# Transformer block: causal grouped-query attention, then routed and shared experts

A Trainium2 kernel in raw Bass, and a series of changes to it. Each change is traced through the code, then its result is given.

The kernel loops over four batches of eight 128-token tiles: layer norm, the QKV projection, rotary embedding, and fp16 high and low parts of q and k stacked so that one matmul gives accurate scores. A first pass of score matmuls fills PSUM banks 0, 1 and 7, and the Vector engine reduces each unit to row maxima in `rmax`. A second pass forms transposed scores, the Scalar engine takes exponentials, Pool zeroes the future keys of diagonal tiles, and a matmul with `v_ones` gives outputs and row sums together. Routing, expert and closing normalisation phases follow. Semaphores order the engines; `plan_attention` fixes the attention order of the Tensor, Scalar and Pool queues on the host, while the Vector queue walks `EARLY` and then `STREAM`.

## The inputs

The reference program's inputs, by name, type and shape:

~~~text
L0_attn_x: float32 [4, 1024, 512]
L0_attn_Wq: float32 [512, 512]
L0_attn_Wk: float32 [512, 128]
L0_attn_Wv: float32 [512, 128]
L0_attn_Wo: float32 [512, 512]
L0_ffn_gate_w: float32 [64, 512]
L0_ffn_gate_up_proj: float32 [64, 512, 384]
L0_ffn_down_proj: float32 [64, 192, 512]
L0_ffn_shared_gate_w: float32 [384, 512]
L0_ffn_shared_up_w: float32 [384, 512]
L0_ffn_shared_down_w: float32 [512, 384]
~~~

## The kernel

This version passes the check below. Parts that the changes do not touch are left out, as marked.

~~~python
import numpy as np
import concourse.bass as bass
from concourse import mybir
from contextlib import ExitStack
NB, S, D = 4, 1024, 512
H, KVH, HD = 32, 8, 16
REP = H // KVH
P = 128
TT = S // P
NT = NB * TT
DC = D // P
NROT = H + KVH
NQK = NROT * HD
NQKV = NQK + KVH * HD
E, TOPK, CAP = 64, 6, 128
I, SI = 192, 384
IH = I // 2
SIC = SI // P
ROW = D + E + 1
TOKCOL = D + E
T = NB * S
EPS = 1e-5
NEG = -3.0e38
SROWS = 3 * HD
BROWS = SROWS + 2
ROWT = 64
HALF = 512
QPH = HALF // P
ONE = 2.0 ** 15
LEAST = 2.0 ** -100
SCALE_BITS = float(256 << 23)
UNSCALE = HD ** -0.5 / 16.0
def score_units():
    first, second = [], []
    for half, out in ((0, first), (1, second)):
        for kh in range(half + 1):
            for q in range(QPH * half, QPH * (half + 1)):
                w = min(HALF, (q + 1) * P - HALF * kh)
                if 2 * w <= HALF:
                    out += [(half, q, kh, w, (parity, parity + 2)) for parity in range(2)]
                else:
                    out += [(half, q, kh, w, (h,)) for h in range(REP)]
    return first, second
FIRST, SECOND = score_units()
UNITS = FIRST + SECOND
NU = len(UNITS)
NU0 = len(FIRST)
PUNITS = [(qh, kt, max(0, kt * P - qh * HALF)) for qh in range(2) for kt in range(QPH * (qh + 1))]
NP = len(PUNITS)
HALF1 = QPH
DIAG = [kt * P >= qh * HALF for qh, kt, _ in PUNITS]
NDIAG = sum(DIAG)
SLOTS = 4
BANKS = (0, 1, 7)
LAST_Q = TT - 1
# ... lines 56 to 68 left out
def stream_items():
    items = [("u", 0, u) for q in range(LAST_Q - 1, TT) for u in range(NU) if UNITS[u][1] == q]
    for g in range(KVH):
        follow = [("u", g + 1, u) for u in range(NU)] if g + 1 < KVH else []
        if follow:
            follow.insert(NU0 + 10, ("t0", g + 1))
        follow.insert(min(4, len(follow)) if g else 0, ("t1", g))
        items += follow
    return items
STACK_BANK = [4 + j % 2 for j in range(3 * (TT - 1))] + [6] * 3
EARLIER = []
EARLY = early_plan()
STREAM = stream_items()
BANK_OF, BEFORE, RANK = {}, {}, {}
# ... lines 83 to 93 left out
PER_BATCH = len(RANK)
def plan_attention():
    LAT, DRAIN, ROWS = 0.06, 0.17, 2.1
    FAR = 1e9
# ... lines 98 to 114 left out
    def before(key):
        g, i = key[0], key[1]
        return (g, i - 1) if i else (g - 1, NP - 1)
    def act_choices():
        out = []
        for j, at in turned.items():
            if j not in stacked:
                out.append((max(now["act"], at + LAT), 0, ("stack", j)))
        if expq and expq[0] in st:
            g, i, p = expq[0]
            at = st[expq[0]] + LAT
            n = NP * g + i - SLOTS
            if n >= 0 and p == 0:
                at = max(at, pv.get((n // NP, n % NP), FAR) + LAT)
            out.append((max(now["act"], at), 3, ("exp",) + expq[0]))
        if rawq:
            last = (rawq[0][0], HALF1 - 1 if rawq[0][1] == 0 else NP - 1)
            if last in pv:
                out.append((max(now["act"], pv[last] + LAT), 2, ("raw",) + rawq[0]))
        for item, at in moved.items():
            if item not in freed:
                out.append((max(now["act"], at + LAT), 1, ("max", item)))
        return [c for c in out if c[0] < FAR]
    def pool_choices():
        out = []
        if maskq and maskq[0] + (1,) in ex:
            out.append((max(now["pool"], ex[maskq[0] + (1,)] + LAT), 0, ("mask",) + maskq[0]))
        if finq:
            g, half = finq[0]
            unit = ("u", g, NU0 - 1 if half == 0 else NU - 1)
            if unit in red:
                out.append((max(now["pool"], red[unit] + LAT), 1, ("fin",) + finq[0]))
        if vq and (vq[0] - 2, NP - 1) in pv:
            out.append((max(now["pool"], pv[vq[0] - 2, NP - 1] + LAT), 2, ("v", vq[0])))
        return out
    def follow():
        while True:
            if redq and redq[0] in scored:
                item = redq.pop(0)
                w, heads = UNITS[item[2]][3:]
                now["dve"] = red[item] = max(now["dve"], scored[item] + LAT) + 0.065 + len(heads) * w / 960 + (0.065 * (len(heads) - 1) if UNITS[item[2]][1] // QPH == UNITS[item[2]][2] else 0)
                if item[2] == NU - 1:
                    now["dve"] = red[item] = now["dve"] + 0.3
                continue
            choices = act_choices()
            if choices:
                at, _, what = min(choices)
                act.append(what)
                if what[0] == "exp":
                    expq.pop(0)
                    now["act"] = ex[what[1:]] = at + 0.172 + 2 * (HALF - PUNITS[what[2]][2]) / 1200
                elif what[0] == "raw":
                    rawq.pop(0)
                    now["act"] = copied[what[1:]] = at + 0.6
                elif what[0] == "stack":
                    now["act"] = stacked[what[1]] = at + 1.02
                else:
                    now["act"] = freed[what[1]] = at + 0.27
                    rows[what[1]] = now["act"] + ROWS
                continue
            choices = pool_choices()
            if choices:
                at, _, what = min(choices)
                pool.append(what)
                if what[0] == "mask":
                    maskq.pop(0)
                    now["pool"] = mask[what[1:]] = at + 0.64
                elif what[0] == "fin":
                    finq.pop(0)
                    now["pool"] = at + 0.9
# ... lines 185 to 190 left out
    def bank_free(item):
        occupant = held[BANK_OF[item]]
        if occupant is None:
            return 0.0
        return (red if occupant[0] == "u" else freed).get(occupant, FAR) + LAT
    def can_score(item):
        if UNITS[item[2]][1] < LAST_Q or item[1] > 0:
            return 0.0
        return stacked.get(2, FAR) + LAT
    while stq or pvq or ring or stackq:
# ... lines 201 to 214 left out
        if stq:
            g, i, p = stq[0]
            at = now["pe"]
            if g or i:
                at = max(at, ex.get(before(stq[0]) + (p,), FAR) + LAT)
            if p == 0 and i in (0, HALF1):
                at = max(at, rows.get(("t1" if i else "t0", g), FAR) + LAT)
            choices.append((at, 3, "st"))
        if pvq:
            g, i = pvq[0]
            at = max(now["pe"], ex.get((g, i, 1), FAR) + LAT)
            if DIAG[i]:
                at = max(at, mask.get((g, i), FAR) + LAT)
            if i == 0:
                at = max(at, vcopy.get(g, FAR) + LAT)
                at = max(at, copied.get((g - 1, 1), FAR) + LAT if g else stacked.get(2, FAR) + LAT)
            if i == HALF1:
                at = max(at, copied.get((g, 0), FAR) + LAT)
            choices.append((at, 4, "pv"))
        at, _, what = min(choices)
        if what == "stack":
            j = stackq.pop(0)
            now["pe"] = at + 0.61
            turned[j] = now["pe"] + DRAIN
            pe.append(("stack", j))
        elif what == "st":
            key = stq.pop(0)
            now["pe"] = at + (HALF - PUNITS[key[1]][2]) / 2400 + 0.006
            st[key] = now["pe"] + DRAIN
            pe.append(("st",) + key)
        elif what == "pv":
            key = pvq.pop(0)
            now["pe"] = at + 0.18 + (HALF - PUNITS[key[1]][2]) / 600 + 0.01
            pv[key] = now["pe"] + DRAIN
            pe.append(("pv",) + key)
        else:
            items = tuple(ring.pop(0) for _ in range(1))
            if what == "max":
                now["pe"] = at + 0.06
                moved[items[0]] = now["pe"] + DRAIN
            else:
                half, q, kh, w, heads = UNITS[items[0][2]]
                now["pe"] = at + len(heads) * (w / 2400 + 0.004)
            for item in items:
                scored[item] = now["pe"] + DRAIN
                held[BANK_OF[item]] = item
            pe.append(("ring", items))
    follow()
    return pe, act, pool
PE_ORDER, ACT_ORDER, POOL_ORDER = plan_attention()
def program(nc, x, w_qkv, w_o, gate_w, w_gu, w_dn, sh_gu, sh_dn, rope_c, rope_s, out, x1_d, acc_d, acc2_d, disp_d):
    f32, bf16, f16 = mybir.dt.float32, mybir.dt.bfloat16, mybir.dt.float16
    i32, u32 = mybir.dt.int32, mybir.dt.uint32
    ALU, AX, ACT = mybir.AluOpType, mybir.AxisListType.X, mybir.ActivationFunctionType
    ctx = ExitStack()
    with ctx:
        def sb(name, shape, dt, where=ctx):
            return where.enter_context(nc.sbuf_tensor(name, shape, dt))
        def sem(name):
            return ctx.enter_context(nc.semaphore(name))
        id_f = sb("id_f", [P, P], f32)
        minus_half = sb("minus_half", [P, TT], f32)
        id_h = sb("id_h", [P, P], f16)
        ps = ctx.enter_context(nc.psum_tensor("ps", [P, 8, 512], f32))
        psh = [ps[:, k, :].bitcast(f16) for k in range(8)]
        att = ExitStack()
        wqkv_sb = sb("wqkv_sb", [P, DC, NQKV], f32, att)
        wo_sb = sb("wo_sb", [P, DC, D], f32, att)
        gw_sb = sb("gw_sb", [P, DC, E], f32, att)
        shgu_sb = sb("shgu_sb", [P, DC, 2 * SI], f32, att)
        shdn_sb = sb("shdn_sb", [P, SIC, D], f32, att)
        ropec_sb = sb("ropec_sb", [P, TT, HD], f32, att)
        ropes_sb = sb("ropes_sb", [P, TT, HD], f32, att)
        future = sb("future", [P, HALF], f32, att)
        wmax = sb("wmax", [P, 2], f32, att)
        wtop = sb("wtop", [2, 1], f32, att)
        wdiag = sb("wdiag", [2, 2], f32, att)
        wpow = sb("wpow", [P, 2], f32, att)
        wscale = sb("wscale", [P, 2], f32, att)
        unscale = sb("unscale", [P, 1], f32, att)
        stk_q = [sb(f"stk_q{k}", [P, H, 4, HD], f16, att) for k in range(2)]
        stk_k = [sb(f"stk_k{k}", [P, KVH, 2, 4, HD], f16, att) for k in range(2)]
        before = sb("before", [P, P], bf16, att)
        ones_b = sb("ones_b", [P, P], bf16, att)
        iota_e = sb("iota_e", [P, E], f32, att)
        blank = sb("blank", [P, ROW], f32, att)
        tok = sb("tok", [P, 1], f32, att)
        kT = sb("kT", [P, KVH, S], f16, att)
        v_all = sb("v_all", [P, TT, KVH, HD], f32, att)
        v_ones = [sb(f"v_ones{k}", [P, TT, 32], f32, att) for k in range(2)]
        raw = sb("raw", [P, KVH, S], f32, att)
        rmax = sb("rmax", [P, 48], f32, att)
        nm = sb("nm", [P, 16], f32, att)
# ... lines 308 to 318 left out
        qa = ExitStack()
        qT = sb("qT", [P, 2, H // 2, HALF], f16, qa)
        wa = ExitStack()
        xT = [sb(f"xT{k}", [P, DC, P], f32, wa) for k in range(2)]
# ... lines 323 to 326 left out
        wa = ExitStack()
        pr = [sb(f"pr{k}", [P, REP, HALF], f32, wa) for k in range(SLOTS)]
        wa.close()
        qa.close()
# ... lines 331 to 373 left out
        XT = NT // (E // 4)
        ex.close()
        fi = ExitStack()
        FT = 2
        FB = 6
# ... lines 379 to 431 left out
        ENGINES, PHASES = 5, 2
        def wait_apart(eng, s, value):
            eng.wait_ge(s, value)
            eng.sem_inc(waits_passed, 1)
        def end_phase(eng, b, phase):
            eng.drain().then_inc(phase_end, 1)
            wait_apart(eng, phase_end, (b * PHASES + phase + 1) * ENGINES)
        def end_late_phase(eng, k):
            eng.drain().then_inc(phase_end, 1)
            eng.wait_ge(phase_end, (NB * PHASES + k + 1) * ENGINES)
# ... lines 442 to 447 left out
        def _(sp):
# ... lines 449 to 453 left out
            def load_x(b, t):
                sp.dma_start(xin[t % 2][:], x_t[bass.ds(TT * b + t, 1)].squeeze(0)).then_inc(x_in[t % 2], 16)
            with sp.Fori(0, NB) as b:
# ... lines 457 to 459 left out
                def rows(g, half):
                    gg = KVH * b + g
                    sp.wait_ge(maxT_copied, 2 * gg + half + 1)
                    for part in range(2):
                        for parity in range(2):
                            row = ROWT * parity + SROWS + part
                            sp.dma_start(qT[row:row + 1, half, bass.ds(2 * g, 2), :],
                                         mT[half][16 * part + 8 * parity:16 * part + 8 * parity + 8, :]).then_inc(max_rows[half], 16)
                rows(0, 0)
                blank_rows = disp_d.rearrange("(g e p) c -> g p e c", g=KVH, p=P)
                def clear(g):
                    sp.dma_start(acc2_t[bass.ds(TT * b + g, 1)].squeeze(0), blank[:, 0:D]).then_inc(acc_blank, 16)
                    with sp.If(b < 1):
                        sp.dma_start(blank_rows[bass.ds(g, 1)].squeeze(0),
                                     blank[:].unsqueeze(1).broadcast_to((P, E // KVH, ROW))).then_inc(disp_blank, 16)
# ... lines 475 to 504 left out
            def load_weights(e, k):
                sp.dma_start(gu_sb[k][:], w_gu[bass.ds(e, 1)].squeeze(0)).then_inc(ew_in[k], 16)
                sp.dma_start(dn_sb[k][:], w_dn[bass.ds(e, 1)].squeeze(0)).then_inc(ew_in[k], 16)
            def load_rows(e, k):
                sp.dma_start(gx[k][:], disp_d[bass.ds(CAP * e, CAP)]).then_inc(gx_in[k], 16)
            def load_x1(i):
                sp.dma_start(x1_all[:, bass.ds(XT * i, XT), :],
                             x1_t[bass.ds(XT * i, XT)].rearrange("n p d -> p n d")).then_inc(x1_back, 16)
# ... lines 513 to 528 left out
            def load_f(j, k):
                sp.dma_start(fy[k][:], acc_f[j]).then_inc(f_in[k], 16)
                sp.dma_start(fz[k][:], acc2_f[j]).then_inc(f_in[k], 16)
# ... lines 532 to 542 left out
        def _(pe):
# ... lines 544 to 547 left out
            pe.matmul(ps[:, 7, 0:2], v_ones[0][0:2, 0:4, :].rearrange("p t c -> p (t c)"), wdiag[:],
                      start=True, stop=True).then_inc(wmax_spread, 1)
            pe.wait_ge(scale_ready, 1)
            XTB = 6
            def bank2(k):
                return ps[:, 2 * k:2 * k + 2, :].rearrange("p a n -> p (a n)")
            with pe.Fori(0, NB) as b:
                def x_transpose(t):
                    n = TT * b + t
                    pe.wait_ge(xn_ready, n + 1)
                    if t >= 1:
                        pe.wait_ge(xt_copied, n)
                    for c in range(DC):
                        last = pe.transpose(ps[:, XTB, c * P:(c + 1) * P], xn[t % 2][:, c * P:(c + 1) * P], id_f[:])
                    last.then_inc(xt_done, 1)
# ... lines 563 to 574 left out
                def stack_transpose(t, j):
# ... lines 576 to 578 left out
                    if t == TT - 1:
                        pe.wait_ge(stack_copied, 3 * n + j)
                    elif 3 * t + j >= 2:
                        pe.wait_ge(stack_copied, 3 * n + j - 1)
                    bank = psh[STACK_BANK[3 * t + j]]
                    for i in range(8):
                        if j < 2:
                            src = stk_q[t % 2][:, 16 * j + 2 * i:16 * j + 2 * i + 2, :, :].rearrange("p h k d -> p (h k d)")
                        else:
                            src = stk_k[t % 2][:, i, :, :, :].rearrange("p r k d -> p (r k d)")
                        last = pe.transpose(bank[:, i * P:(i + 1) * P], src, id_h[:])
                    last.then_inc(stack_done, 1)
                def free_bank(item):
                    held = BEFORE[item]
                    if held is None:
                        if BANK_OF[item] < 2:
                            pe.wait_ge(qkv_read, TT * b + TT - 1)
                    elif held[0] == "u":
                        pe.wait_ge(sc_reduced, PER_BATCH * b + RANK[held] + 1)
                    else:
                        pe.wait_ge(maxT_copied, 2 * (KVH * b + held[1]) + (held[0] == "t1") + 1)
                def score_units(items):
                    for item in items:
                        half, q, kh, w, heads = UNITS[item[2]]
                        for k, h in enumerate(heads):
                            r = ROWT * (h % 2)
                            last = pe.matmul(ps[:, BANK_OF[item], k * w:(k + 1) * w],
                                             qT[r:r + SROWS, half, 2 * item[1] + h // 2, q % QPH * P:(q % QPH + 1) * P],
                                             kT[r:r + SROWS, item[1], kh * HALF:kh * HALF + w], start=True, stop=True)
                        last.then_inc(sc_done, 1)
                def max_transpose(item, bank):
                    half = int(item[0] == "t1")
                    pe.wait_ge(max_ready, 2 * (KVH * b + item[1]) + half + 1)
                    pe.transpose(psh[bank][0:32, 0:P], mb[half][:], id_h[:]).then_inc(maxT_done, 1)
                def ring(items):
                    for item in items:
                        free_bank(item)
                        if item[0] == "u" and item[1] == 0:
                            pe.wait_ge(stack_copied, 3 * (TT * b + UNITS[item[2]][1] + 1))
                    if items[0][0] == "u":
                        score_units(items)
                    else:
                        max_transpose(items[0], BANK_OF[items[0]])
                x_transpose(0)
                for s in range(TT + 1):
                    early = [item for step, item in EARLY if step == s]
                    for c in range(DC):
                        if s < TT:
                            qkv_chunk(s, c)
                        if s >= 2 and c < 3:
                            stack_transpose(s - 2, c)
                        if early and (c >= 1 or s == TT):
                            ring([early.pop(0)])
                    if s + 1 < TT:
# ... lines 633 to 684 left out
                for s in range(TT + 3):
# ... lines 686 to 716 left out
                    if 0 <= t < TT:
                        pe.wait_ge(pick_ready, TT * b + t + 1)
                        pe.matmul(ps[:, 6, E:2 * E], before[:], pick[:], start=True, stop=False)
                        pe.matmul(ps[:, 6, E:2 * E], ones_b[:], taken[:], start=False, stop=True).then_inc(pos_done, 1)
                    t = s - 1
                    if 0 <= t < TT:
# ... lines 723 to 771 left out
            end_late_phase(pe, 0)
            def expert(i, k, skip_first=False, last_one=False):
                e = 4 * i + k
                gu = ps[:, 1 + k % 2, 0:2 * I]
                def half_gate_up(c0):
                    for c in range(c0, c0 + 2):
                        last = pe.matmul(gu, gxT[k % 2][:, c, :], gu_sb[k][:, c, :], start=c == 0, stop=c == DC - 1)
                    return last
# ... lines 780 to 794 left out
            def hidden_transpose(e, k2):
                pe.wait_ge(eh_ready, e + 1)
                for c in range(2):
                    last = pe.transpose(ps[0:IH, 3, c * P:(c + 1) * P], eh[k2][:, c * IH:(c + 1) * IH], id_f[:])
                last.then_inc(eht_done, 1)
            def down(e, k):
                pe.wait_ge(ehT_copied, e + 1)
                if not (isinstance(e, int) and e < 2):
                    pe.wait_ge(eo_ready, e - 1)
                for c in range(2):
                    last = pe.matmul(ps[:, 4 + k % 2, :], ehT[k % 2][:, c, :], dn_sb[k][:, c, :], start=c == 0, stop=c == 1)
                last.then_inc(edn_done, 1)
# ... lines 807 to 822 left out
        def _(act):
# ... lines 824 to 834 left out
            with act.Fori(0, NB) as b:
                def copy_xT(t):
                    act.wait_ge(xt_done, TT * b + t + 1)
                    act.activation(xT[t % 2][:].rearrange("p c j -> p (c j)"), ps[:, 6, :], ACT.Copy).then_inc(xt_copied, 1)
                def copy_stack(t, j):
                    n = TT * b + t
                    act.wait_ge(stack_done, 3 * n + j + 1)
                    src = psh[STACK_BANK[3 * t + j]].rearrange("p (h j) -> p h j", j=P)
                    dst = (qT[:, t // QPH, 8 * j:8 * j + 8, t % QPH * P:(t % QPH + 1) * P] if j < 2 else kT[:, :, t * P:(t + 1) * P])
                    act.activation(dst, src, ACT.Copy).then_inc(stack_copied, 1)
                def highs(t):
                    n = TT * b + t
                    k = t % 2
                    act.wait_ge(rot_ready, n + 1)
                    if t >= 2:
                        act.wait_ge(stack_done, 3 * (n - 1))
                    act.activation(stk_q[k][:, :, 0:3:2, :],
                                   rot[k][:, 0:H, :].unsqueeze(2).broadcast_to((P, H, 2, HD)), ACT.Copy)
                    act.activation(stk_k[k][:].rearrange("p g r k d -> p (g r) (k d)")[:, :, 0:2 * HD],
                                   rot[k][:, H:NROT, :].unsqueeze(2).broadcast_to((P, KVH, 4, HD)),
                                   ACT.Copy).then_inc(high_ready, 1)
                def copy_maxT(item):
                    half = int(item[0] == "t1")
                    act.wait_ge(maxT_done, 2 * (KVH * b + item[1]) + half + 1)
                    act.activation(mT[half][:], psh[BANK_OF[item]][0:32, 0:P], ACT.Copy).then_inc(maxT_copied, 1)
                copy_xT(0)
                for s in range(TT + 1):
# ... lines 862 to 883 left out
                def copy_outputs(g, half):
                    gg = KVH * b + g
                    act.wait_ge(pv_done, NP * gg + (HALF1 if half == 0 else NP))
                    act.activation(raw[:, g, half * HALF:(half + 1) * HALF],
                                   ps[:, 6, :], ACT.Copy).then_inc(pv_copied, 1)
                def exponentials(g, i, pair):
                    gg = KVH * b + g
                    c0 = PUNITS[i][2]
                    act.wait_ge(st_done, 2 * NP * gg + 2 * i + pair + 1)
                    if pair == 0 and NP * g + i >= SLOTS:
                        act.wait_ge(pv_done, NP * gg + i - SLOTS + 1)
                    act.activation(pr[i % SLOTS][:, 2 * pair:2 * pair + 2, 0:HALF - c0],
                                   ps[:, 2 + 2 * pair:4 + 2 * pair, 0:HALF - c0], ACT.Exp,
                                   scale=factor).then_inc(exp_done, 1)
# ... lines 898 to 945 left out
            def copy_rowsT(e, k):
                act.wait_ge(gxt_done, e + 1)
                act.activation(gxT[k % 2][:].rearrange("p c j -> p (c j)"), ps[:, 0, :], ACT.Copy).then_inc(gxT_copied, 1)
            def expert(e, k, skip_first=False, last_one=False):
                if not last_one:
                    copy_rowsT(e + 1, k + 1)
                if not skip_first:
                    hiddenT(e - 1, k - 1)
                act.wait_ge(egu_done, e + 1)
                if not skip_first:
                    act.wait_ge(eh_ready, e)
                act.activation(esg[:], ps[:, 1 + k % 2, 0:I], ACT.Silu).then_inc(esg_ready, 1)
            def hiddenT(e, k):
                act.wait_ge(eht_done, e + 1)
                act.activation(ehT[k % 2][:].rearrange("p c j -> p (c j)"), ps[0:IH, 3, 0:2 * P], ACT.Copy).then_inc(ehT_copied, 1)
# ... lines 961 to 972 left out
        def _(dve):
# ... lines 974 to 978 left out
            def stats(b, t):
                n = TT * b + t
                k = t % 2
                dve.wait_ge(x_in[k], 16 * ((TT // 2) * b + t // 2 + 1))
                dve.bn_stats(st6[:, k, :], xin[k][:])
                dve.drain()
                dve.bn_aggr(mv[:, k, :], st6[:, k, :])
                dve.drain()
                dve.tensor_scalar(vr[:, k:k + 1], mv[:, k, 1:2], EPS, None, ALU.add).then_inc(var_ready, 1)
            def normalise(b, t):
                n = TT * b + t
                k = t % 2
                dve.wait_ge(rstd_ready, n + 1)
                if t >= 2:
                    dve.wait_ge(xt_done, n - 1)
                dve.tensor_scalar(xn[k][:], xin[k][:], mv[:, k, 0:1], rstd[:, k:k + 1],
                                  ALU.subtract, ALU.mult).then_inc(xn_ready, 1)
# ... lines 996 to 1000 left out
            for j, w in qk_w:
                last = dve.tensor_reduce(wmax[:, j:j + 1], w, mybir.AxisListType.XY, ALU.max, apply_absolute_value=True)
            last.then_inc(wmax_ready, 1)
            dve.wait_ge(wmaxT_done, 1)
            dve.tensor_reduce(wtop[:], ps[0:2, 7, 0:P], AX, ALU.max)
            dve.drain()
            dve.tensor_scalar(wdiag[:], id_f[0:2, 0:2], wtop[:], None, ALU.mult).then_inc(wtop_ready, 1)
            dve.wait_ge(wmax_spread, 1)
            dve.tensor_scalar(wpow[:], ps[:, 7, 0:2], LEAST, None, ALU.max)
            dve.drain()
            dve.tensor_scalar(wpow[:].bitcast(i32), wpow[:].bitcast(i32), 0x7F800000, None, ALU.bitwise_and)
            dve.drain()
            dve.tensor_scalar(wscale[:].bitcast(i32), wpow[:].bitcast(i32), -1.0, SCALE_BITS, ALU.mult, ALU.add)
            dve.scalar_tensor_tensor(unscale[:], wpow[:, 0:1], UNSCALE, wpow[:, 1:2], ALU.mult, ALU.mult)
            dve.drain()
# ... lines 1016 to 1018 left out
            with dve.Fori(0, NB) as b:
                def rotate(t):
# ... lines 1021 to 1023 left out
                    acc = ps[:, 2 * k:2 * k + 2, :].rearrange("p a n -> p (a n)")
                    qk = acc[:, 0:NQK].rearrange("p (h d) -> p h d", d=HD)
                    qk2 = acc[:, 0:NQK].rearrange("p (h d two) -> p h d two", d=HD // 2, two=2)
                    cos = ropec_sb[:, t, :].unsqueeze(1).broadcast_to((P, NROT, HD))
                    sn = ropes_sb[:, t, 0:HD // 2].unsqueeze(1).broadcast_to((P, NROT, HD // 2))
                    sp_ = ropes_sb[:, t, HD // 2:HD].unsqueeze(1).broadcast_to((P, NROT, HD // 2))
                    rb2 = rot_b[:].rearrange("p h (d two) -> p h d two", two=2)
                    dve.tensor_tensor(rot_a[:], qk, cos, ALU.mult)
                    dve.tensor_tensor(rb2[:, :, :, 0], qk2[:, :, :, 1], sn, ALU.mult)
                    dve.tensor_tensor(rb2[:, :, :, 1], qk2[:, :, :, 0], sp_, ALU.mult)
                    dve.tensor_copy(v_all[:, t, :, :], acc[:, NQK:NQKV].rearrange("p (h d) -> p h d", d=HD)).then_inc(qkv_read, 1)
                    dve.drain()
                    if t >= 2:
                        dve.wait_ge(low_ready, n - 1)
                        dve.wait_ge(stack_done, 3 * (n - 1))
                    dve.tensor_tensor(rot[k][:], rot_a[:], rot_b[:], ALU.add).then_inc(rot_ready, 1)
                def reduce_unit(item):
                    half, q, kh, w, heads = UNITS[item[2]]
                    n = len(heads)
                    if item[1] and item[2] in (0, NU0):
                        dve.wait_ge(max_ready, 2 * (KVH * b + item[1]) - 1 + (item[2] == NU0))
                    if q // QPH == kh:
                        wait_apart(dve, sc_done, PER_BATCH * b + RANK[item] + 1)
                    else:
                        dve.wait_ge(sc_done, PER_BATCH * b + RANK[item] + 1)
                    base = 16 * (half + kh)
                    dst = rmax[:, base:base + 16].rearrange("p (r h q) -> p r h q", r=2, q=QPH)
                    if q // QPH == kh:
                        for k, h in enumerate(heads):
                            score = ps[:, BANK_OF[item], k * w:(k + 1) * w]
                            last = dve.tensor_tensor_reduce(score, score, future[:, HALF - w:HALF], 1.0, NEG, ALU.add, ALU.max,
                                                            dst[:, h % 2, h // 2:h // 2 + 1, q % QPH])
                        last.then_inc(sc_reduced, 1)
                    else:
                        dve.tensor_reduce(dst[:, heads[0] % 2, heads[0] // 2:heads[0] // 2 + n, q % QPH],
                                          ps[:, BANK_OF[item], 0:n * w].rearrange("p (h k) -> p h k", k=w),
                                          AX, ALU.max).then_inc(sc_reduced, 1)
                    if item[2] == NU - 1:
                        dve.drain()
                        dve.tensor_tensor(rmax[:, 16:32], rmax[:, 16:32], rmax[:, 32:48], ALU.max).then_inc(parts_joined, 1)
                for s in range(TT + 1):
                    if 1 <= s and s + 1 < TT:
                        normalise(b, s + 1)
                    if 1 <= s <= TT:
                        rotate(s - 1)
                    if s + 2 < TT:
                        stats(b, s + 2)
                    for step, item in EARLY:
                        if step == s and item[0] == "u":
                            reduce_unit(item)
                for item in STREAM:
                    if item[0] == "u":
                        reduce_unit(item)
                end_phase(dve, b, 0)
                def layer_stats(src, t, j, inc):
                    dve.bn_stats(cst6[:, j, :], src)
                    dve.drain()
                    dve.bn_aggr(cmv[:, j, :], cst6[:, j, :])
                    dve.drain()
                    dve.tensor_scalar(cvr[:, j:j + 1], cmv[:, j, 1:2], EPS, None, ALU.add).then_inc(inc, 1)
                for s in range(TT + 3):
                    t = s
# ... lines 1086 to 1096 left out
                    if 0 <= t < TT:
                        n = TT * b + t
                        dve.wait_ge(pos_done, n + 1)
                        dve.tensor_tensor(ohpos[:], onehot[:], ps[:, 6, E:2 * E].unsqueeze(1).broadcast_to((P, TOPK, E)), ALU.mult)
                        dve.tensor_tensor(taken[:], taken[:], pick[:], ALU.add)
                        dve.drain()
                        dve.tensor_reduce(posk[:], ohpos[:], AX, ALU.add)
# ... lines 1104 to 1106 left out
                        dve.drain()
                        dve.tensor_tensor(slot_i[:, t % 4, :], slotf[:], over[:], ALU.add).then_inc(slot_ready, 1)
                    t = s - 1
                    if 0 <= t < TT:
# ... lines 1111 to 1119 left out
                    if 0 <= t < TT:
                        n = TT * b + t
                        dve.wait_ge(rt_done, n + 1)
                        if t >= 1:
                            dve.wait_ge(pexp_ready, n)
                        dve.tensor_reduce(nmax[:], ps[:, 6, 0:E], AX, ALU.max, negate=True).then_inc(nmax_ready, 1)
                    t = s - 1
                    if 0 <= t < TT:
# ... lines 1128 to 1131 left out
                    if 0 <= t < TT:
# ... lines 1133 to 1148 left out
                        with nc.allow_low_precision("a sum of zeros and at most one 1"):
                            dve.tensor_reduce(pick[:], onehot[:].rearrange("p k e -> p e k"), AX, ALU.add).then_inc(pick_ready, 1)
                    t = s - 1
                    if 0 <= t < TT:
# ... lines 1153 to 1175 left out
            def gated(e, k):
                dve.wait_ge(esg_ready, e + 1)
                gu = ps[:, 1 + k % 2, :]
                dve.tensor_tensor(eh[k % 2][:], gu[:, I:2 * I], esg[:], ALU.mult).then_inc(eh_ready, 1)
            def scaled_at(i, k, first=False):
                e = 4 * i + k
                dve.wait_ge(edn_done, e + 1)
                if not first:
                    dve.wait_ge(added[k % 2], 16 * (2 * i + k // 2 - 1))
                dve.tensor_copy(etok[k][:], gx[k][:, TOKCOL:TOKCOL + 1].bitcast(i32))
                dve.tensor_scalar(eo[k][:], ps[:, 4 + k % 2, :], gx[k][:, bass.ds(D + e, 1)], None,
                                  ALU.mult).then_inc(eo_ready, 1)
# ... lines 1188 to 1206 left out
            def f_stats(j):
                k = j % 2
                fb = fy[j % FB]
                dve.wait_ge(f_in[j % FB], 32 * (j // FB + 1))
                dve.tensor_tensor(fb[:], fb[:], fz[j % FB][:], ALU.add)
                dve.drain()
                for f in range(FT):
# ... lines 1214 to 1216 left out
                    dve.bn_aggr(fmv[:, k, f, :], fst[:, k, f, :])
                dve.drain()
                dve.tensor_scalar(fvr[:, k, :], fmv[:, k, :, 1], EPS, None, ALU.add).then_inc(fvar_ready, 1)
            f_stats(0)
            for j in range(fin):
                k = j % 2
                if j + 1 < fin:
                    f_stats(j + 1)
                dve.wait_ge(frs_ready, j + 1)
                for f in range(FT):
                    last = dve.tensor_scalar(fy[j % FB][:, f, :], fy[j % FB][:, f, :], fmv[:, k, f, 0:1], frs[:, k, f:f + 1],
                                             ALU.subtract, ALU.mult)
                last.then_inc(fn_ready, 1)
        @block.gpsimd
        def _(pool):
            for m in (id_h, id_f):
                pool.memset(m[:], 0.0)
            pool.memset(minus_half[:], -0.5)
            pool.memset(future[:], 0.0)
            pool.memset(before[:], 0.0)
            pool.memset(ones_b[:], 1.0)
            for k in range(2):
                pool.memset(v_ones[k][:], 1.0)
            pool.memset(blank[:], 0.0)
            pool.iota(tok[:], pattern=[[0, 1]], base=0, channel_multiplier=1, allow_small_or_imprecise_dtypes=True)
            pool.iota(iota_e[:], pattern=[[1, E]], base=0, channel_multiplier=0, allow_small_or_imprecise_dtypes=True)
            pool.drain()
            for m in (id_h, id_f):
                pool.affine_select(out=m[:], in_=m[:], compare_op=ALU.not_equal, fill=1.0, base=0,
                                   pattern=[[-1, P]], channel_multiplier=1)
            pool.affine_select(out=future[:, HALF - P:HALF], in_=future[:, HALF - P:HALF], compare_op=ALU.is_ge, fill=NEG, base=0,
                               pattern=[[-1, P]], channel_multiplier=1)
            pool.affine_select(out=before[:], in_=before[:], compare_op=ALU.is_ge, fill=1.0, base=0,
                               pattern=[[-1, P]], channel_multiplier=1)
            pool.iota(blank[:, TOKCOL:TOKCOL + 1].bitcast(i32), pattern=[[0, 1]], base=T, channel_multiplier=1)
            pool.drain().then_inc(const_ready, 1)
            def power(b, t):
                n = TT * b + t
                k = t % 2
                pool.wait_ge(var_ready, n + 1)
                pool.tensor_tensor(rstd[:, k:k + 1], vr[:, k:k + 1], minus_half[:, 0:1], ALU.pow).then_inc(rstd_ready, 1)
            power(0, 0)
            power(0, 1)
            with pool.Fori(0, NB) as b:
                def lows(t):
                    n = TT * b + t
                    k = t % 2
                    pool.wait_ge(high_ready, n + 1)
                    pool.tensor_tensor(stk_q[k][:, :, 1, :], rot[k][:, 0:H, :], stk_q[k][:, :, 0, :], ALU.subtract)
                    pool.tensor_tensor(stk_k[k][:, :, :, 2, :], rot[k][:, H:NROT, :].unsqueeze(2).broadcast_to((P, KVH, 2, HD)),
                                       stk_k[k][:, :, :, 0, :], ALU.subtract).then_inc(low_ready, 1)
                def finish_half(g, half):
                    gg = KVH * b + g
                    if half == 0:
                        wait_apart(pool, sc_reduced, PER_BATCH * b + RANK["u", g, NU0 - 1] + 1)
                    else:
                        wait_apart(pool, parts_joined, gg + 1)
# ... lines 1274 to 1279 left out
                    pool.drain()
                    pool.tensor_tensor(mb[half][:, 16:32], nm[:], mb[half][:, 0:16], ALU.subtract).then_inc(max_ready, 1)
                for s in range(TT + 1):
                    if s == TT - 1:
# ... lines 1284 to 1288 left out
                def copy_v(g):
                    pool.tensor_copy(v_ones[g % 2][:, :, 0:HD], v_all[:, :, g, :]).then_inc(v_ready, 1)
                def mask(g, i):
                    wait_apart(pool, exp_done, 2 * NP * (KVH * b + g) + 2 * i + 2)
                    tile = pr[i % SLOTS][:, :, 0:P]
                    pool.affine_select(out=tile, in_=tile, compare_op=ALU.is_ge, fill=0.0, base=0,
                                       pattern=[[0, REP], [1, P]], channel_multiplier=-1).then_inc(masked, 1)
                wait_apart(pool, qkv_read, TT * (b + 1))
                copy_v(0)
# ... lines 1298 to 1308 left out
                for s in range(TT + 3):
                    t = s - 1
                    if 0 <= t < TT:
# ... lines 1312 to 1317 left out
                        if t >= 2:
                            pool.wait_ge(x1_out[k], 16 * (TT // 2 * b + t // 2 + 1))
                            pool.wait_ge(x2_ready, n - 1)
                        pool.tensor_tensor(x1[k][:], un[:], xres[k][:], ALU.add).then_inc(x1_ready, 1)
                        pool.wait_ge(cvar_ready, 2 * n + 2)
                        pool.tensor_tensor(crs[:, 1:2], cvr[:, 1:2], minus_half[:, 0:1], ALU.pow).then_inc(crs_ready, 1)
# ... lines 1324 to 1330 left out
                    if 0 <= t < TT:
                        n = TT * b + t
                        wait_apart(pool, slot_ready, n + 1)
                        for k in range(TOPK):
                            pool.indirect_dma_start(
                                out=disp_d, out_offset=bass.IndirectOffsetOnAxis(ap=slot_i[:, t % 4, k:k + 1], axis=0),
                                in_=x2[t % 4][:], in_offset=None, bounds_check=E * CAP - 1,
                                oob_is_err=False).then_inc(sent[t % 4], 16)
                    if s == TT + 1:
                        with pool.If(b < NB - 1):
# ... lines 1341 to 1347 left out
            def add_rows(e, k):
                wait_apart(pool, eo_ready, e + 1)
                pool.indirect_dma_start(
                    out=(acc_d, acc2_d)[k % 2], out_offset=bass.IndirectOffsetOnAxis(ap=etok[k][:], axis=0),
                    in_=eo[k][:], in_offset=None, bounds_check=T + CAP - 1, compute_op=ALU.add).then_inc(added[k % 2], 16)
            pool.wait_ge(acc_blank, 16 * (2 + NT))
            for k in range(4):
# ... lines 1355 to 1364 left out
            def f_sum(j):
                k = j % FB
                pool.wait_ge(fn_ready, j + 1)
                pool.tensor_tensor(fz[k][:], fy[k][:], x1_all[:, FT * j:FT * (j + 1), :], ALU.add).then_inc(fo_ready, 1)
            for j in range(T // (P * FT)):
                k = j % 2
# ... lines 1371 to 1375 left out
def rope_tables():
    half = HD // 2
    inv = (np.float32(1) / np.float32(10000) ** (np.arange(half, dtype=np.float32) / np.float32(half))).astype(np.float32)
    ang = np.outer(np.arange(S, dtype=np.float32), inv)
    c, s = np.cos(ang), np.sin(ang)
    return np.repeat(c, 2, axis=1).astype(np.float32), np.concatenate([-s, s], axis=1).astype(np.float32)
def kernel(**inputs):
# ... lines 1383 to 1400 left out
    args = [nc.dram_tensor(f"{k}_dram", v.shape, f32, kind="ExternalInput").ap() for k, v in arrays.items()]
    out = nc.dram_tensor("out_dram", (T, D), f32, kind="ExternalOutput").ap()
    x1_d = nc.dram_tensor("x1_scratch", (T, D), f32, kind="Internal").ap()
    acc_d = nc.dram_tensor("acc_scratch", (T + CAP, D), f32, kind="Internal").ap()
    acc2_d = nc.dram_tensor("acc2_scratch", (T + CAP, D), f32, kind="Internal").ap()
    disp_d = nc.dram_tensor("dispatch_scratch", (E * CAP, ROW), f32, kind="Internal").ap()
# ... lines 1407 to 1410 left out
~~~

## The check

Each version is built for the chip and then run in the instruction-level simulator with its race detector on. The run must end, and the outputs must be finite and agree with the reference within bounds. A version can fail by a data race (a PSUM bank conflict among them), a semaphore race, a deadlock, NaN or inf, wrong values, a read of memory that it has not written, or a refusal by the build. The simulator fills memory that was never written with NaN and refuses most reads of bytes that still belong to an earlier tile.

## Change 1, to the kernel above

This one passes the check and is taken as given; some later changes start from it.

~~~diff
--- before.py
+++ after.py
@@ -152,7 +152,7 @@
             if redq and redq[0] in scored:
                 item = redq.pop(0)
                 w, heads = UNITS[item[2]][3:]
-                now["dve"] = red[item] = max(now["dve"], scored[item] + LAT) + 0.065 + len(heads) * w / 960 + (0.065 * (len(heads) - 1) if UNITS[item[2]][1] // QPH == UNITS[item[2]][2] else 0)
+                now["dve"] = red[item] = max(now["dve"], scored[item] + LAT) + 0.065 + len(heads) * w / 960
                 if item[2] == NU - 1:
                     now["dve"] = red[item] = now["dve"] + 0.3
                 continue
@@ -254,7 +254,7 @@
                 moved[items[0]] = now["pe"] + DRAIN
             else:
                 half, q, kh, w, heads = UNITS[items[0][2]]
-                now["pe"] = at + len(heads) * (w / 2400 + 0.004)
+                now["pe"] = at + len(heads) * (w / 2400 + 0.004 + (0.086 if q // QPH == kh else 0))
             for item in items:
                 scored[item] = now["pe"] + DRAIN
                 held[BANK_OF[item]] = item
@@ -286,6 +286,7 @@
         ropec_sb = sb("ropec_sb", [P, TT, HD], f32, att)
         ropes_sb = sb("ropes_sb", [P, TT, HD], f32, att)
         future = sb("future", [P, HALF], f32, att)
+        junk = sb("junk", [P, HALF], f32, att)
         wmax = sb("wmax", [P, 2], f32, att)
         wtop = sb("wtop", [2, 1], f32, att)
         wdiag = sb("wdiag", [2, 2], f32, att)
@@ -1039,13 +1040,10 @@
                     dve.tensor_tensor(rot[k][:], rot_a[:], rot_b[:], ALU.add).then_inc(rot_ready, 1)
                 def reduce_unit(item):
                     half, q, kh, w, heads = UNITS[item[2]]
+                    dve.wait_ge(sc_done, PER_BATCH * b + RANK[item] + 1)
                     n = len(heads)
                     if item[1] and item[2] in (0, NU0):
                         dve.wait_ge(max_ready, 2 * (KVH * b + item[1]) - 1 + (item[2] == NU0))
-                    if q // QPH == kh:
-                        wait_apart(dve, sc_done, PER_BATCH * b + RANK[item] + 1)
-                    else:
-                        dve.wait_ge(sc_done, PER_BATCH * b + RANK[item] + 1)
                     base = 16 * (half + kh)
                     dst = rmax[:, base:base + 16].rearrange("p (r h q) -> p r h q", r=2, q=QPH)
                     if q // QPH == kh:
~~~

## Change 2, on top of change 1

~~~diff
--- before.py
+++ after.py
@@ -1048,8 +1048,8 @@
                     dst = rmax[:, base:base + 16].rearrange("p (r h q) -> p r h q", r=2, q=QPH)
                     if q // QPH == kh:
                         for k, h in enumerate(heads):
-                            score = ps[:, BANK_OF[item], k * w:(k + 1) * w]
-                            last = dve.tensor_tensor_reduce(score, score, future[:, HALF - w:HALF], 1.0, NEG, ALU.add, ALU.max,
+                            last = dve.tensor_tensor_reduce(junk[:, 0:w], ps[:, BANK_OF[item], k * w:(k + 1) * w],
+                                                            future[:, HALF - w:HALF], 1.0, NEG, ALU.add, ALU.max,
                                                             dst[:, h % 2, h // 2:h // 2 + 1, q % QPH])
                         last.then_inc(sc_reduced, 1)
                     else:
~~~

The change sends the elementwise output of `tensor_tensor_reduce` to `junk` in SBUF, where it was written back over the scores in `ps`. Two things are to be checked: whether successive writes of `junk` by the Vector engine are ordered with no wait between them, and whether each `tensor_tensor_reduce` can carry the plain `sc_done` or `max_ready` wait in front of it.

Every `tensor_tensor_reduce` now writes `junk[:, 0:w]`, always from column 0. Unit 0 has `q` = 0 and `kh` = 0, so `w` is 128 and, since `2 * w <= HALF`, its heads are (0, 2). Two instructions in a row write the same 128 columns. No `dve.wait_ge` and no `dve.drain()` stands between them, and `last.then_inc(sc_reduced, 1)` follows only the second. In the version it starts from, the two wrote disjoint columns `k * w:(k + 1) * w` of the bank. The Trainium skill's page "VectorE: DVE Perf Modes" calls the flush after a Vector op a start-to-start gap and not a visibility fence, so queue order alone does not show the first write finished. The two writes of `junk` are unordered.

`sc_done` is sound: its wait stands ahead of the unit's first head, and the second follows in the FIFO. `max_ready` applies only where `item[1]` is nonzero.

`junk` serves only as an output, so a chip's results would not suffer. The check's rule on unordered writes is broken, and the race is in the first diagonal unit.

Verdict: it fails with a data race.

Result: the version failed with a data race.

~~~text
RaceCondition: Single-core race (core 0)
WRITE(junk) without proper synchronization with prior op WRITE(junk) which is DVE instruction #54, but this WRITE is only synchronized with DVE instructions through #52.
Prior Instruction I-6682 : DVE TENSOR_TENSOR_REDUCE_ADD_MAX wait:S[sc_done]>=R[DVE_tmp_6679] out=[dt.float32@junk_set:[[512, 128], [1, 128]], dt.float32@rmax_set:[[48, 128], [4, 1]]] in=[dt.float32@ps_set+3584:[[4096, 128], [1, 128]], dt.float32@future_set+384:[[512, 128], [1, 128]], -300000000000000000000000000000000000000, 1] isa_opcode=174 verify=True op_name=TENSOR_TENSOR_REDUCE_ADD_MAX rd1_en=True subdim=0 shape=CustomDveShape.TTSS imm2=0.0 row=1 perf_max=0 stateful=False 
[cut]
~~~

## Change 3, on top of change 1

~~~diff
--- before.py
+++ after.py
@@ -285,8 +285,8 @@
         shdn_sb = sb("shdn_sb", [P, SIC, D], f32, att)
         ropec_sb = sb("ropec_sb", [P, TT, HD], f32, att)
         ropes_sb = sb("ropes_sb", [P, TT, HD], f32, att)
-        future = sb("future", [P, HALF], f32, att)
-        junk = sb("junk", [P, HALF], f32, att)
+        sel = sb("sel", [P, 2, P], bf16, att)
+        above = sb("above", [P, P + ROWT], bf16, att)
         wmax = sb("wmax", [P, 2], f32, att)
         wtop = sb("wtop", [2, 1], f32, att)
         wdiag = sb("wdiag", [2, 2], f32, att)
@@ -1046,16 +1046,9 @@
                         dve.wait_ge(max_ready, 2 * (KVH * b + item[1]) - 1 + (item[2] == NU0))
                     base = 16 * (half + kh)
                     dst = rmax[:, base:base + 16].rearrange("p (r h q) -> p r h q", r=2, q=QPH)
-                    if q // QPH == kh:
-                        for k, h in enumerate(heads):
-                            score = ps[:, BANK_OF[item], k * w:(k + 1) * w]
-                            last = dve.tensor_tensor_reduce(score, score, future[:, HALF - w:HALF], 1.0, NEG, ALU.add, ALU.max,
-                                                            dst[:, h % 2, h // 2:h // 2 + 1, q % QPH])
-                        last.then_inc(sc_reduced, 1)
-                    else:
-                        dve.tensor_reduce(dst[:, heads[0] % 2, heads[0] // 2:heads[0] // 2 + n, q % QPH],
-                                          ps[:, BANK_OF[item], 0:n * w].rearrange("p (h k) -> p h k", k=w),
-                                          AX, ALU.max).then_inc(sc_reduced, 1)
+                    dve.tensor_reduce(dst[:, heads[0] % 2, heads[0] // 2:heads[0] // 2 + n, q % QPH],
+                                      ps[:, BANK_OF[item], 0:n * w].rearrange("p (h k) -> p h k", k=w),
+                                      AX, ALU.max).then_inc(sc_reduced, 1)
                     if item[2] == NU - 1:
                         dve.drain()
                         dve.tensor_tensor(rmax[:, 16:32], rmax[:, 16:32], rmax[:, 32:48], ALU.max).then_inc(parts_joined, 1)
@@ -1230,7 +1223,8 @@
             for m in (id_h, id_f):
                 pool.memset(m[:], 0.0)
             pool.memset(minus_half[:], -0.5)
-            pool.memset(future[:], 0.0)
+            pool.memset(sel[:], 0.0)
+            pool.memset(above[:], 0.0)
             pool.memset(before[:], 0.0)
             pool.memset(ones_b[:], 1.0)
             for k in range(2):
@@ -1242,8 +1236,14 @@
             for m in (id_h, id_f):
                 pool.affine_select(out=m[:], in_=m[:], compare_op=ALU.not_equal, fill=1.0, base=0,
                                    pattern=[[-1, P]], channel_multiplier=1)
-            pool.affine_select(out=future[:, HALF - P:HALF], in_=future[:, HALF - P:HALF], compare_op=ALU.is_ge, fill=NEG, base=0,
-                               pattern=[[-1, P]], channel_multiplier=1)
+            for k in range(2):
+                part = sel[:, k, ROWT * k:ROWT * k + ROWT]
+                for base in (0, -ROWT):
+                    pool.affine_select(out=part, in_=part, compare_op=ALU.not_equal, fill=1.0, base=base,
+                                       pattern=[[-1, ROWT]], channel_multiplier=1)
+                    pool.drain()
+            pool.affine_select(out=above[:], in_=above[:], compare_op=ALU.is_ge, fill=NEG, base=0,
+                               pattern=[[-1, P + ROWT]], channel_multiplier=1)
             pool.affine_select(out=before[:], in_=before[:], compare_op=ALU.is_ge, fill=1.0, base=0,
                                pattern=[[-1, P]], channel_multiplier=1)
             pool.iota(blank[:, TOKCOL:TOKCOL + 1].bitcast(i32), pattern=[[0, 1]], base=T, channel_multiplier=1)
~~~

The change replaces `future` and `junk` with constants `sel` and `above`, and reduces every score unit with a plain `tensor_reduce` that adds no mask. Two things are to be checked: whether row maxima taken over unmasked diagonal scores still give a correct softmax, and whether the Pool writes of `sel` and `above` are ordered, with no use of `future` left.

The unit's span `w` ends with the diagonal block, so a row's maximum now also covers up to 127 future keys. It can only be larger, and no exponential grows. Pool's `mask` sets future entries of `pr[i % SLOTS][:, :, 0:P]` to 0.0 after the exponential, and the planner holds a diagonal `pv` behind it. Row sums come from the columns of 1.0 in `v_ones`, in the same product as the outputs. The maximum is thus one factor common to numerator and sum, and it cancels; a row would have to trail a future key by 87 in the exponent before fp32 lost its sum. The reduction fills the same `rmax` columns: heads (0, 2) give slots 0 and 1 of parity 0.

`sel` and `above` are zeroed before `pool.drain()`. The two selects on each `part` are separated by a drain, `above` is selected after those, and `pool.drain().then_inc(const_ready, 1)` closes the group. The mask operand and the Pool setup of `future` both go. The pair takes 896 bytes per partition where 4,096 were held.

Verdict: it passes the check.

Result: the version passed the check.

## Change 4, to the kernel above

~~~diff
--- before.py
+++ after.py
@@ -286,6 +286,7 @@
         ropec_sb = sb("ropec_sb", [P, TT, HD], f32, att)
         ropes_sb = sb("ropes_sb", [P, TT, HD], f32, att)
         future = sb("future", [P, HALF], f32, att)
+        junk = sb("junk", [P, HALF], f32, att)
         wmax = sb("wmax", [P, 2], f32, att)
         wtop = sb("wtop", [2, 1], f32, att)
         wdiag = sb("wdiag", [2, 2], f32, att)
@@ -1050,8 +1051,8 @@
                     dst = rmax[:, base:base + 16].rearrange("p (r h q) -> p r h q", r=2, q=QPH)
                     if q // QPH == kh:
                         for k, h in enumerate(heads):
-                            score = ps[:, BANK_OF[item], k * w:(k + 1) * w]
-                            last = dve.tensor_tensor_reduce(score, score, future[:, HALF - w:HALF], 1.0, NEG, ALU.add, ALU.max,
+                            last = dve.tensor_tensor_reduce(junk[:, 0:w], ps[:, BANK_OF[item], k * w:(k + 1) * w],
+                                                            future[:, HALF - w:HALF], 1.0, NEG, ALU.add, ALU.max,
                                                             dst[:, h % 2, h // 2:h // 2 + 1, q % QPH])
                         last.then_inc(sc_reduced, 1)
                     else:
~~~

The change adds a `junk` buffer in SBUF and directs the elementwise output of `tensor_tensor_reduce` there, where it was written back over the scores in `ps`. Two things are to be checked: whether back-to-back Vector writes of `junk` are ordered without a wait between them, and whether SBUF has room for `junk` beside the buffers live with it.

The new output operand is `junk[:, 0:w]`, the same starting column for every head and every unit. Diagonal units with `w` of 128 or 256 carry two heads, so the `for k, h in enumerate(heads)` loop issues two `tensor_tensor_reduce` back to back. `wait_apart(dve, sc_done, ...)` runs once, before the loop; it counts score units finished on the Tensor engine and says nothing of the completion of the loop's own Vector instructions. Inside the loop there is no wait and no drain, and `sc_reduced` rises only after the last head. Before the change head k wrote `k * w:(k + 1) * w` of its bank, so the two outputs never met. Now both cover columns 0 to `w` - 1. The Vector engine takes instructions in order, but starting in order does not make the earlier write complete. Already in unit 0, heads 0 and 2 write the same 128 columns with nothing ordering them.

The buffer costs 512 × 4 = 2,048 bytes per partition, about a hundredth of the usable 208 KiB; room is not what decides.

Since `junk` is only ever an output, a chip would still produce the right maxima. The check's ordering rule is what is broken.

Verdict: it fails with a data race.

Result: the version failed with a data race.

~~~text
RaceCondition: Single-core race (core 0)
WRITE(junk) without proper synchronization with prior op WRITE(junk) which is DVE instruction #54, but this WRITE is only synchronized with DVE instructions through #52.
Prior Instruction I-6683 : DVE TENSOR_TENSOR_REDUCE_ADD_MAX out=[dt.float32@junk_set:[[512, 128], [1, 128]], dt.float32@rmax_set:[[48, 128], [4, 1]]] in=[dt.float32@ps_set+3584:[[4096, 128], [1, 128]], dt.float32@future_set+384:[[512, 128], [1, 128]], -300000000000000000000000000000000000000, 1] isa_opcode=174 verify=True op_name=TENSOR_TENSOR_REDUCE_ADD_MAX rd1_en=True subdim=0 shape=CustomDveShape.TTSS imm2=0.0 row=1 perf_max=0 stateful=False 
[cut]
~~~

## Change 5, on top of change 1

~~~diff
--- before.py
+++ after.py
@@ -1040,7 +1040,6 @@
                     dve.tensor_tensor(rot[k][:], rot_a[:], rot_b[:], ALU.add).then_inc(rot_ready, 1)
                 def reduce_unit(item):
                     half, q, kh, w, heads = UNITS[item[2]]
-                    dve.wait_ge(sc_done, PER_BATCH * b + RANK[item] + 1)
                     n = len(heads)
                     if item[1] and item[2] in (0, NU0):
                         dve.wait_ge(max_ready, 2 * (KVH * b + item[1]) - 1 + (item[2] == NU0))
@@ -1048,8 +1047,8 @@
                     dst = rmax[:, base:base + 16].rearrange("p (r h q) -> p r h q", r=2, q=QPH)
                     if q // QPH == kh:
                         for k, h in enumerate(heads):
-                            score = ps[:, BANK_OF[item], k * w:(k + 1) * w]
-                            last = dve.tensor_tensor_reduce(score, score, future[:, HALF - w:HALF], 1.0, NEG, ALU.add, ALU.max,
+                            last = dve.tensor_tensor_reduce(junk[:, 0:w], ps[:, BANK_OF[item], k * w:(k + 1) * w],
+                                                            future[:, HALF - w:HALF], 1.0, NEG, ALU.add, ALU.max,
                                                             dst[:, h % 2, h // 2:h // 2 + 1, q % QPH])
                         last.then_inc(sc_reduced, 1)
                     else:
~~~

The change removes the `sc_done` wait from `reduce_unit` and sends the elementwise output of `tensor_tensor_reduce` to `junk`. Two things are to be checked: whether consecutive Vector writes of `junk` need no wait between them, and whether every reduction of a bank of `ps` is ordered after the matmuls of `score_units` that fill it.

`junk[:, 0:w]` is one target for all heads, and unit 0 issues heads 0 and 2 with no wait or drain between them. Their two writes cover the same 128 columns unordered, which is a fault. It needs the second head's instruction to appear.

The first head's instruction already reads `ps[:, BANK_OF[item], 0:w]`. `score_units` fills that bank on the Tensor engine and signals through `last.then_inc(sc_done, 1)`. With the deleted line gone, `reduce_unit` holds a single wait, on `max_ready`, under `if item[1] and item[2] in (0, NU0)`. In group 0 `item[1]` is 0, so unit 0 waits for nothing; in later groups only 2 of 40 units wait, and on Pool's work for the group before.

Separate queues run independently, so the reduction may read while the matmuls are writing, or before them. The Trainium skill's page "PSUM — Partial Sum Buffer" says two engines on one bank and quadrant at once raise a collision and a colliding read returns wrong data. This conflict is met at head 0, before `junk` is written twice, and it could harm a chip as well.

Verdict: it fails with a data race.

Result: the version failed with a data race.

~~~text
PsumBankConflict: PSUM bank conflict (core 0): DVE READ(ps) and the earlier PE WRITE(ps) both use PSUM bank 7, partitions 0-31, and nothing orders them: the earlier instruction is PE instruction #88 and engine DVE is only synchronized with PE instructions through #62. Two engines may not access one 2048-byte PSUM bank within the same 32-partition quadrant at the same time, reads included and whether or not their bytes overlap (here partitions 0-127 on PE and 0-127 on DVE): the bank is one single-ported RAM per partition and the hardware does not arbitrate. On trn2 the NEFF runs to completion and NRT reports TRAINIUM_NC_ERROR_TYPE_PSUM_COLLISION (NRT_EXEC_COMPLETED_WITH_ERR, code 1004), a colliding read can return corrupted data and a colliding Activation or DVE write is mostly dropped; measured for every pairing of a PE write, an Activation read or write and a DVE read or write in one block, clean across quadrants and across banks. Order the two with a semaphore wait, or put them on different banks. (neuron-cc's scheduler fences such pairs, in a pass concourse does not run; Tile serializes the accesses to each PSUM bank.)
[cut]
~~~

## Change 6, on top of change 3

~~~diff
--- before.py
+++ after.py
@@ -599,14 +599,29 @@
                     else:
                         pe.wait_ge(maxT_copied, 2 * (KVH * b + held[1]) + (held[0] == "t1") + 1)
                 def score_units(items):
-                    for item in items:
-                        half, q, kh, w, heads = UNITS[item[2]]
-                        for k, h in enumerate(heads):
+                    g = items[0][1]
+                    for k in range(len(UNITS[items[0][2]][4])):
+                        stage = []
+                        for item in items:
+                            half, q, kh, w, heads = UNITS[item[2]]
+                            h = heads[k]
                             r = ROWT * (h % 2)
-                            last = pe.matmul(ps[:, BANK_OF[item], k * w:(k + 1) * w],
-                                             qT[r:r + SROWS, half, 2 * item[1] + h // 2, q % QPH * P:(q % QPH + 1) * P],
-                                             kT[r:r + SROWS, item[1], kh * HALF:kh * HALF + w], start=True, stop=True)
-                        last.then_inc(sc_done, 1)
+                            o = ps[:, BANK_OF[item], k * w:(k + 1) * w]
+                            diag = q // QPH == kh
+                            last = pe.matmul(o, qT[r:r + SROWS, half, 2 * g + h // 2, q % QPH * P:(q % QPH + 1) * P],
+                                             kT[r:r + SROWS, g, kh * HALF:kh * HALF + w], start=True, stop=not diag)
+                            if diag:
+                                stage.append((o, r, w))
+                            elif k == len(heads) - 1:
+                                last.then_inc(sc_done, 1)
+                        for o, r, w in stage:
+                            pe.matmul(o[:, w - P:w], sel[r:r + ROWT, 0, :], above[r:r + ROWT, r:r + P],
+                                      start=False, stop=False)
+                        for o, r, w in stage:
+                            last = pe.matmul(o[:, w - ROWT:w], sel[r:r + ROWT, 1, :], above[r:r + ROWT, r:r + ROWT],
+                                             start=False, stop=True)
+                            if k == len(heads) - 1:
+                                last.then_inc(sc_done, 1)
                 def max_transpose(item, bank):
                     half = int(item[0] == "t1")
                     pe.wait_ge(max_ready, 2 * (KVH * b + item[1]) + half + 1)
@@ -1040,7 +1055,6 @@
                     dve.tensor_tensor(rot[k][:], rot_a[:], rot_b[:], ALU.add).then_inc(rot_ready, 1)
                 def reduce_unit(item):
                     half, q, kh, w, heads = UNITS[item[2]]
-                    dve.wait_ge(sc_done, PER_BATCH * b + RANK[item] + 1)
                     n = len(heads)
                     if item[1] and item[2] in (0, NU0):
                         dve.wait_ge(max_ready, 2 * (KVH * b + item[1]) - 1 + (item[2] == NU0))
~~~

The change makes `score_units` add the causal mask on diagonal units by matmuls of `sel` and `above`, and removes the `sc_done` wait from `reduce_unit`. Two things are to be checked: whether the mask matmuls accumulate onto the intended rows and columns of each score block, and whether each reduction still runs only after the matmuls of its unit have finished.

`sel[r:r + ROWT, 0, :]` holds a 1 where row m, for m below 64, meets partition r + m, and zeros for rows 64 to 127. The first mask matmul therefore adds `above[r + m, r + n]`, which is `NEG` for n > m, to the last 128 columns. `sel[:, 1, :]` does this for rows 64 to 127 on the last 64 columns. Both carry `start=False` and lie inside columns the score matmul has just written, so they accumulate where intended.

Unit 0 has heads (0, 2), so its bank now receives six matmuls, and `sc_done` rises on the sixth. The `tensor_reduce` reads all 256 of those columns. After the deletion `reduce_unit` waits only on `max_ready`, and only if `item[1]` is nonzero; for group 0 that is never. The Vector engine thus reaches the read without looking at `sc_done`, while the Tensor queue runs on its own.

Nothing orders the read after any of the six writes. They share one bank and all four quadrants, so the data race is in the first unit. On a chip the engines can collide, or the maximum can be taken from old contents.

Verdict: it fails with a data race.

Result: the version failed with a data race.

~~~text
PsumBankConflict: PSUM bank conflict (core 0): DVE READ(ps) and the earlier PE WRITE(ps) both use PSUM bank 7, partitions 0-31, and nothing orders them: the earlier instruction is PE instruction #92 and engine DVE is only synchronized with PE instructions through #62. Two engines may not access one 2048-byte PSUM bank within the same 32-partition quadrant at the same time, reads included and whether or not their bytes overlap (here partitions 0-127 on PE and 0-127 on DVE): the bank is one single-ported RAM per partition and the hardware does not arbitrate. On trn2 the NEFF runs to completion and NRT reports TRAINIUM_NC_ERROR_TYPE_PSUM_COLLISION (NRT_EXEC_COMPLETED_WITH_ERR, code 1004), a colliding read can return corrupted data and a colliding Activation or DVE write is mostly dropped; measured for every pairing of a PE write, an Activation read or write and a DVE read or write in one block, clean across quadrants and across banks. Order the two with a semaphore wait, or put them on different banks. (neuron-cc's scheduler fences such pairs, in a pass concourse does not run; Tile serializes the accesses to each PSUM bank.)
[cut]
~~~

## Change 7, on top of change 3

~~~diff
--- before.py
+++ after.py
@@ -599,14 +599,29 @@
                     else:
                         pe.wait_ge(maxT_copied, 2 * (KVH * b + held[1]) + (held[0] == "t1") + 1)
                 def score_units(items):
-                    for item in items:
-                        half, q, kh, w, heads = UNITS[item[2]]
-                        for k, h in enumerate(heads):
+                    g = items[0][1]
+                    for k in range(len(UNITS[items[0][2]][4])):
+                        stage = []
+                        for item in items:
+                            half, q, kh, w, heads = UNITS[item[2]]
+                            h = heads[k]
                             r = ROWT * (h % 2)
-                            last = pe.matmul(ps[:, BANK_OF[item], k * w:(k + 1) * w],
-                                             qT[r:r + SROWS, half, 2 * item[1] + h // 2, q % QPH * P:(q % QPH + 1) * P],
-                                             kT[r:r + SROWS, item[1], kh * HALF:kh * HALF + w], start=True, stop=True)
-                        last.then_inc(sc_done, 1)
+                            o = ps[:, BANK_OF[item], k * w:(k + 1) * w]
+                            diag = q // QPH == kh
+                            last = pe.matmul(o, qT[r:r + SROWS, half, 2 * g + h // 2, q % QPH * P:(q % QPH + 1) * P],
+                                             kT[r:r + SROWS, g, kh * HALF:kh * HALF + w], start=True, stop=not diag)
+                            if diag:
+                                stage.append((o, r, w))
+                            elif k == len(heads) - 1:
+                                last.then_inc(sc_done, 1)
+                        for o, r, w in stage:
+                            pe.matmul(o[:, w - P:w], sel[r:r + ROWT, 0, :], above[r:r + ROWT, r:r + P],
+                                      start=False, stop=False)
+                        for o, r, w in stage:
+                            last = pe.matmul(o[:, w - ROWT:w], sel[r:r + ROWT, 1, :], above[r:r + ROWT, r:r + ROWT],
+                                             start=False, stop=True)
+                            if k == len(heads) - 1:
+                                last.then_inc(sc_done, 1)
                 def max_transpose(item, bank):
                     half = int(item[0] == "t1")
                     pe.wait_ge(max_ready, 2 * (KVH * b + item[1]) + half + 1)
~~~

The change makes `score_units` add the causal mask on diagonal units by two further accumulating matmuls of `sel` and `above`. Two things are to be checked: whether the slices of `sel` and `above` put the mask on exactly the future keys of each score block, and whether `sc_done` rises once per unit, on the last matmul that writes its bank.

With r = 0 or 64, `sel[r + p, 0, m]` is 1 exactly where p = m, for m below 64. The first mask matmul adds `above[r + m, r + n]` over the last 128 columns: `NEG` where n > m. `sel[r + p, 1, 64 + j]` is 1 where p = j, so the second adds `NEG` to rows 64 + j where column 64 + n has n > j. Rows 64 and up keep keys 0 to 63 of the block, all in their past. The widest slice, `above[r:r + ROWT, r:r + P]` with r = 64, ends at column 192, the buffer's width. -3.0e38 is finite in bf16.

`ring` gets one item at a time, so `stage` holds at most one entry. A diagonal unit raises `sc_done` on the second mask matmul of its last head, any other on its last score matmul: once each. Matmuls end in program order, so the bank is complete when the Vector wait passes.

The constants are ready too. `x_transpose(0)` waits for `xn_ready`, `normalise` for `rstd_ready`, and Pool's `power` follows the drain that ends the constants.

Verdict: it passes the check.

Result: the version passed the check.

## Change 8, on top of change 3

~~~diff
--- before.py
+++ after.py
@@ -254,7 +254,7 @@
                 moved[items[0]] = now["pe"] + DRAIN
             else:
                 half, q, kh, w, heads = UNITS[items[0][2]]
-                now["pe"] = at + len(heads) * (w / 2400 + 0.004 + (0.086 if q // QPH == kh else 0))
+                now["pe"] = at + len(heads) * (w / 2400 + 0.004)
             for item in items:
                 scored[item] = now["pe"] + DRAIN
                 held[BANK_OF[item]] = item
@@ -599,14 +599,29 @@
                     else:
                         pe.wait_ge(maxT_copied, 2 * (KVH * b + held[1]) + (held[0] == "t1") + 1)
                 def score_units(items):
-                    for item in items:
-                        half, q, kh, w, heads = UNITS[item[2]]
-                        for k, h in enumerate(heads):
+                    g = items[0][1]
+                    for k in range(len(UNITS[items[0][2]][4])):
+                        stage = []
+                        for item in items:
+                            half, q, kh, w, heads = UNITS[item[2]]
+                            h = heads[k]
                             r = ROWT * (h % 2)
-                            last = pe.matmul(ps[:, BANK_OF[item], k * w:(k + 1) * w],
-                                             qT[r:r + SROWS, half, 2 * item[1] + h // 2, q % QPH * P:(q % QPH + 1) * P],
-                                             kT[r:r + SROWS, item[1], kh * HALF:kh * HALF + w], start=True, stop=True)
-                        last.then_inc(sc_done, 1)
+                            o = ps[:, BANK_OF[item], k * w:(k + 1) * w]
+                            diag = q // QPH == kh
+                            last = pe.matmul(o, qT[r:r + SROWS, half, 2 * g + h // 2, q % QPH * P:(q % QPH + 1) * P],
+                                             kT[r:r + SROWS, g, kh * HALF:kh * HALF + w], start=True, stop=not diag)
+                            if diag:
+                                stage.append((o, r, w))
+                            elif k == len(heads) - 1:
+                                last.then_inc(sc_done, 1)
+                        for o, r, w in stage:
+                            pe.matmul(o[:, w - P:w], sel[r:r + ROWT, 0, :], above[r:r + ROWT, r:r + P],
+                                      start=False, stop=False)
+                        for o, r, w in stage:
+                            last = pe.matmul(o[:, w - ROWT:w], sel[r:r + ROWT, 1, :], above[r:r + ROWT, r:r + ROWT],
+                                             start=False, stop=True)
+                            if k == len(heads) - 1:
+                                last.then_inc(sc_done, 1)
                 def max_transpose(item, bank):
                     half = int(item[0] == "t1")
                     pe.wait_ge(max_ready, 2 * (KVH * b + item[1]) + half + 1)
~~~

The change makes `score_units` add the causal mask by accumulating matmuls of `sel` and `above`, and drops the planner's extra cost for diagonal units. Two things are to be checked: whether every wait can be met in the orders that `plan_attention` then returns, and whether each head's accumulation in a bank is complete before the next head's `start=True` matmul.

The edited cost is added to `now["pe"]` after an item has been popped from `ring`; it moves `scored` and later planned times, and no condition. Ring, score and `pv` queues are fixed lists, a unit's bank is fixed by `BANK_OF`, and the exponential slot by `i % SLOTS`. A Tensor choice whose predecessor is missing stands at `FAR` = 1e9 or later and loses to any ready one, `act_choices` drops such entries, and `pool_choices` tests for recorded keys. Taking one item makes no other unready, so different times can only interleave ready work differently, and the planned orders can be run as they stand. The Vector queue follows `EARLY` and `STREAM`, built before the planner runs.

In `score_units` the loop over `k` is outermost and `items` holds one unit, so head k issues its score matmul and both mask matmuls before head k + 1 begins. The Trainium skill's page "PSUM — Partial Sum Buffer" says a first matmul clears the written-bits of its whole bank but not the data. Head k has no accumulation left by then, its columns `k * w:(k + 1) * w` are not rewritten, and its sums survive. `sc_done` rises on the unit's last matmul, which `reduce_unit` awaits.

Verdict: it passes the check.

Result: the version passed the check.
